# A change to a kernel

A Trainium2 kernel in raw Bass for eight cores. Each change is traced through the code before it is run; then its result is given, and at the end why.

## The inputs

From the reference program:

~~~python
kernel_name = 'mk_seq_postln_d1_jaxref_1024_0453b4'
def setup_inputs(seed: int = 0):
    np.random.seed(seed)
    _w = jnp.asarray
    def _L0_attn_setup():
        import jax, jax.numpy as jnp
        import numpy as np
        D_MODEL = 1024
        N_HEADS = 16
        D_LATENT = 256
        HEAD_DIM = D_MODEL // N_HEADS
        def apply_rope(x):
            B, T, H, D = x.shape
            inv_freq = 1.0 / 10000.0 ** (jnp.arange(0, D, 2, dtype=jnp.float32) / D)
            t = jnp.arange(T, dtype=jnp.float32)
            freqs = t[:, None] * inv_freq[None, :]
            sin_f = jnp.sin(freqs)[None, :, None, :]
            cos_f = jnp.cos(freqs)[None, :, None, :]
            x1, x2 = jnp.split(x, 2, axis=-1)
            return jnp.concatenate([x1 * cos_f - x2 * sin_f, x1 * sin_f + x2 * cos_f], axis=-1)
        key = jax.random.key(seed)
        ks = jax.random.split(key, 10)
        B, T = (4, 4096)
        s = lambda fan_in: 1.0 / np.sqrt(fan_in)
        return {'x': jax.random.normal(ks[0], (B, T, D_MODEL), dtype=jnp.float32), 'Wq': jax.random.normal(ks[1], (D_MODEL, D_MODEL), dtype=jnp.float32) * s(D_MODEL), 'bq': jnp.zeros((D_MODEL,), jnp.float32), 'Wdown': jax.random.normal(ks[2], (D_MODEL, D_LATENT), dtype=jnp.float32) * s(D_MODEL), 'bdown': jnp.zeros((D_LATENT,), jnp.float32), 'Wup': jax.random.normal(ks[3], (D_LATENT, 2 * D_MODEL), dtype=jnp.float32) * s(D_LATENT), 'bup': jnp.zeros((2 * D_MODEL,), jnp.float32), 'Wout': jax.random.normal(ks[4], (D_MODEL, D_MODEL), dtype=jnp.float32) * s(D_MODEL), 'bout': jnp.zeros((D_MODEL,), jnp.float32)}
    _L0_attn_in = _L0_attn_setup()
    def _L0_ffn_setup():
        import jax, jax.numpy as jnp
        import numpy as np
        DIM = 1024
        HIDDEN = 3072
        SCALE = 1.0 / 127.0
        def _dequant(w_int, dtype):
            return w_int.astype(dtype) * jnp.asarray(SCALE, dtype)
        key = jax.random.key(seed)
        k_x, k_g, k_u, k_d = jax.random.split(key, 4)
        x = jax.random.normal(k_x, (4, 2048, DIM), dtype=jnp.float32)
        w_gate = jax.random.randint(k_g, (HIDDEN, DIM), -127, 128, dtype=jnp.int32)
        w_up = jax.random.randint(k_u, (HIDDEN, DIM), -127, 128, dtype=jnp.int32)
        w_down = jax.random.randint(k_d, (DIM, HIDDEN), -127, 128, dtype=jnp.int32)
        return {'x': x, 'w_gate': w_gate, 'w_up': w_up, 'w_down': w_down}
    _L0_ffn_in = _L0_ffn_setup()
    _d = {
        "L0_attn_x": _L0_attn_in["x"],
        "L0_attn_Wq": _L0_attn_in["Wq"],
        "L0_attn_bq": _L0_attn_in["bq"],
        "L0_attn_Wdown": _L0_attn_in["Wdown"],
        "L0_attn_bdown": _L0_attn_in["bdown"],
        "L0_attn_Wup": _L0_attn_in["Wup"],
        "L0_attn_bup": _L0_attn_in["bup"],
        "L0_attn_Wout": _L0_attn_in["Wout"],
        "L0_attn_bout": _L0_attn_in["bout"],
        "L0_ffn_w_gate": _L0_ffn_in["w_gate"],
        "L0_ffn_w_up": _L0_ffn_in["w_up"],
        "L0_ffn_w_down": _L0_ffn_in["w_down"],
    }
    _x0 = _d["L0_attn_x"]
    _d["L0_attn_x"] = jax.random.normal(jax.random.fold_in(jax.random.key(seed), 1), (4, 8192, 1024), dtype=_x0.dtype)
    del _x0
    return _d
~~~

## The kernel

This version passes the check below. Parts that the changes do not touch are left out, as marked.

~~~python
import contextlib
import itertools
import numpy as np
import ml_dtypes
import concourse.bass as bass
import concourse.mybir as mybir
from concourse.bass_utils import run_bass_kernel_spmd
F32 = mybir.dt.float32
BF16 = mybir.dt.bfloat16
I32 = mybir.dt.int32
AF = mybir.ActivationFunctionType
ALU = mybir.AluOpType
AX = mybir.AxisListType
NCORES = 8
D = 1024
NH = 16
HD = 64
DL = 256
FF = 3072
TPC = 4096
ST = 512
NST = TPC // ST
NCH = TPC // 128
NB = 4
NM = FF // 128
EPS = 1e-5
SCL_FF = 1.0 / (127.0 * 127.0)
FIRST = ["L0", "L1"] + [f"K{j}" for j in range(8)] + [f"Q{j}" for j in range(8)]
VALUES = [f"V{m}{n}" for m in range(4) for n in range(2)]
PART = {
    (0, 0): ["L0", "L1", "V00"], (0, 1): ["Q0", "V01"],
# ... lines 32 to 35 left out
PART0 = {
    (0, 0): VALUES, (0, 1): [],
    (1, 0): ["L0", "L1"], (1, 1): ["V00", "V01", "V10", "V11", "Q0", "Q1"],
    (2, 0): ["V20", "V21", "V30", "V31", "Q2"], (2, 1): ["K0", "K1", "K2", "Q3"],
    (3, 0): ["Q4", "K3", "Q5"], (3, 1): ["K4", "K5", "Q6", "K6", "Q7", "K7"],
}
LEAD = 5
def on_act(s, u):
    return {"L": 1, "V": 0, "Q": 2, "K": 0 if s and u in ("K5", "K7") else 2}[u[0]]
def on_dve(s, u):
    return {"L": 0, "V": 1, "Q": 0, "K": 2 - on_act(s, u)}[u[0]]
def build_units():
    units = [(0, u) for u in FIRST]
    span = {}
    for s in range(1, NST):
        for c in range(4):
            for part in range(2):
                a = len(units)
                units += [(0 if s == 1 and c == 0 else s, u) for u in (PART0 if s == 1 else PART)[c, part]]
                span[s - 1, c, part] = (a, len(units))
    act = list(itertools.accumulate(on_act(s, u) for s, u in units))
    dve = list(itertools.accumulate(on_dve(s, u) for s, u in units))
    return units, span, act, dve
def build_nc():
    nc = bass.Bass("TRN2", target_bir_lowering=False)
    xt_d = nc.dram_tensor("xt", [NST, 128, 8 * ST], F32, kind="ExternalInput")
    xr_d = nc.dram_tensor("xr", [TPC, D], F32, kind="ExternalInput")
    wq_d = nc.dram_tensor("wq", [128, 8192], F32, kind="ExternalInput")
    wd_d = nc.dram_tensor("wd", [128, 2048], F32, kind="ExternalInput")
    wupk_d = nc.dram_tensor("wupk", [128, 2048], F32, kind="ExternalInput")
    wupv_d = nc.dram_tensor("wupv", [128, 2048], F32, kind="ExternalInput")
    wout_d = nc.dram_tensor("wout", [128, 8192], F32, kind="ExternalInput")
    wgu_d = nc.dram_tensor("wgu", [NM, 128, 2048], I32, kind="ExternalInput")
    wdn_d = nc.dram_tensor("wdn", [128, NM * 1024], I32, kind="ExternalInput")
    bias_d = nc.dram_tensor("bias", [128, 37], F32, kind="ExternalInput")
    bv_d = nc.dram_tensor("bv", [128, 1024], F32, kind="ExternalInput")
    bo_d = nc.dram_tensor("bo", [128, 1024], F32, kind="ExternalInput")
    odd_d = nc.dram_tensor("odd", [128, 16], I32, kind="ExternalInput")
    y_d = nc.dram_tensor("y", [TPC, D], F32, kind="ExternalOutput")
    v_s = [nc.dram_tensor(f"v_s{i}", [128, 4096], BF16) for i in range(2)]
    x1_s = nc.dram_tensor("x1_s", [TPC, D], BF16)
    wgu_s = nc.dram_tensor("wgu_s", [NM, 128, 2048], BF16)
    units, span, act_upto, dve_upto = build_units()
    NU = len(units)
    place = {(s, u): n for n, (s, u) in enumerate(units)}
    done = [max(place[s, u] for u in FIRST) for s in range(NST)]
# ... lines 82 to 84 left out
    late = contextlib.ExitStack()
    early = contextlib.ExitStack()
    stage = contextlib.ExitStack()
    with ctx:
        def sb(name, shape, dt, where=ctx):
            return where.enter_context(nc.sbuf_tensor(name, shape, dt))
        def sem(name):
            return ctx.enter_context(nc.semaphore(name))
        bias = sb("bias_sb", [128, 37], F32)
        bq, bk, bl, parity = bias[:, 0:16], bias[:, 16:32], bias[:, 32:34], bias[:, 34:36]
# ... lines 95 to 98 left out
        rstd = [sb(f"rstd{i}", [128, 1], F32) for i in range(2)]
        ve = [sb(f"ve{i}", [128, 1], F32) for i in range(2)]
        nmr = [sb(f"nmr{i}", [128, 1], F32) for i in range(2)]
        wgu = [sb(f"wgu{i}", [128, 2048], BF16) for i in range(4)]
        x1t0 = sb("x1t0", [128, 8 * 1024], BF16)
        sil = [sb(f"sil{i}", [128, 512], BF16) for i in range(4)]
        th = [sb(f"th{i}", [128, 512], F32) for i in range(2)]
        qh0 = sb("qh0", [128, 4096], BF16, late)
        kh0 = sb("kh0", [128, 4096], BF16, late)
        xt_f = sb("xt_f", [128, 4096], F32, stage)
        wd_f = sb("wd_f", [128, 2048], F32, stage)
        wupk_f = sb("wupk_f", [128, 2048], F32, stage)
        wq_f = sb("wq_f", [128, 8192], F32, stage)
        stage.close()
        wout = sb("wout_sb", [128, 8192], BF16, late)
        vg = [sb(f"vg{i}", [128, 4096], BF16, late) for i in range(2)]
        xb = [sb(f"xb{i}", [128, 1024], F32, late) for i in range(4)]
        qh = [qh0, sb("qh1", [128, 4096], BF16, late)]
        kh = [kh0, sb("kh1", [128, 4096], BF16, late)]
# ... lines 118 to 124 left out
        pt = [sb(f"pt{i}", [128, 512], BF16, late) for i in range(2)]
        zb = [sb(f"zb{i}", [128, 2048], BF16, late) for i in range(2)]
        ot = [sb(f"ot{i}", [128, 1024], BF16, late) for i in range(2)]
        x1b = [sb(f"x1b{i}", [128, 1024], BF16, late) for i in range(2)]
        bo = sb("bo_sb", [128, 1024], F32, late)
        wq = sb("wq_sb", [128, 8192], BF16, early)
        wd = sb("wd_sb", [128, 2048], BF16, early)
        wupk = sb("wupk_sb", [128, 2048], BF16, early)
        wupv = sb("wupv_sb", [128, 2048], BF16, early)
        bv = sb("bv_sb", [128, 1024], F32, early)
        xt = [sb(f"xt{i}", [128, 8 * ST], BF16, early) for i in range(2)]
        lat = sb("lat", [128, 2 * ST], BF16, early)
        vst = sb("vst", [128, 4096], BF16, early)
# ... lines 138 to 147 left out
        sp_ = ctx.enter_context(nc.psum_tensor("sp", [128, 2048], F32))
        pj = [ctx.enter_context(nc.psum_tensor(f"pj{i}", [128, 512], F32)) for i in range(4)]
        c_ld, bv_ld, bo_ld = sem("c_ld"), sem("bv_ld"), sem("bo_ld")
        xt0_ld = [sem(f"xt0_ld{c}") for c in range(8)]
        wd_ld, wk_ld = [sem(f"wd_ld{i}") for i in range(2)], [sem(f"wk_ld{i}") for i in range(2)]
        wq_ld = [sem(f"wq_ld{j}") for j in range(8)]
        wv_ld, wo_ld = sem("wv_ld"), sem("wo_ld")
        xt_ld = [sem(f"xt_ld{i}") for i in range(2)]
        xr_ld = [sem(f"xr_ld{i}") for i in range(4)]
        v_st, v_ld = sem("v_st"), [sem(f"v_ld{i}") for i in range(2)]
# ... lines 158 to 161 left out
        x1t_ld = [sem(f"x1t_ld{i}") for i in range(2)]
        x1r_ld = [sem(f"x1r_ld{i}") for i in range(3)]
        y_st = [sem(f"y_st{i}") for i in range(3)]
        dve_cast = sem("dve_cast")
        pe_ring, pe_s, pe_av, pe_o = sem("pe_ring"), sem("pe_s"), sem("pe_av"), sem("pe_o")
        act_ring, dve_ring = sem("act_ring"), sem("dve_ring")
        act_pk, dve_pk, dve_max, dve_sub = sem("act_pk"), sem("dve_pk"), sem("dve_max"), sem("dve_sub")
        act_exp, dve_sum, dve_rec, dve_wz = sem("act_exp"), sem("dve_sum"), sem("dve_rec"), sem("dve_wz")
        pool_pr, dve_pt, dve_z, act_ot = sem("pool_pr"), sem("dve_pt"), sem("dve_z"), sem("act_ot")
        pool_zero, pool_xb = sem("pool_zero"), sem("pool_xb")
# ... lines 172 to 174 left out
        dve_h, pe_dn, dve_r2, act_y = sem("dve_h"), sem("pe_dn"), sem("dve_r2"), sem("act_y")
        spg = sp_[:, :].rearrange("p (n c t) -> p n c t", n=16, t=2)
        def sync_prog(sp):
            sp.dma_start(wd_f[:, 0:1024], wd_d[:, 0:1024]).then_inc(wd_ld[0], 16)
            for c in range(8):
                sp.dma_start(xt_f[:, c * ST:(c + 1) * ST], xt_d[0, :, c * ST:(c + 1) * ST]).then_inc(xt0_ld[c], 16)
            sp.dma_start(wd_f[:, 1024:2048], wd_d[:, 1024:2048]).then_inc(wd_ld[1], 16)
            for i in range(2):
                sp.dma_start(wupk_f[:, 1024 * i:1024 * (i + 1)],
                             wupk_d[:, 1024 * i:1024 * (i + 1)]).then_inc(wk_ld[i], 16)
            for j in range(8):
                sp.dma_start(wq_f[:, j * 1024:(j + 1) * 1024], wq_d[:, j * 1024:(j + 1) * 1024]).then_inc(wq_ld[j], 16)
            def rows(j):
                sp.dma_start(xb[j % 4][:, :], xr_d[128 * j:128 * (j + 1), :]).then_inc(xr_ld[j % 4], 16)
            def values_out(s):
                sp.wait_ge(dve_ring, dve_upto[vdone[s]])
                sp.dma_start(v_s[s % 2][:, :], vst[:, :]).then_inc(v_st, 16)
            def values_in(s):
                sp.wait_ge(v_st, 16 * (s + 1))
                if s >= 2:
                    sp.wait_ge(pe_av, 8 * (s - 1))
                sp.dma_start(vg[s % 2][:, :].rearrange("p (i e) -> p i e", i=16),
                             bass.AP(v_s[s % 2], 0, [[256, 128], [32768, 16], [1, 256]])).then_inc(v_ld[s % 2], 16)
            def gate_up(n):
                sp.dma_start(wgu[n % 4][:, :], wgu_s[n % NM, :, :]).then_inc(wgu_ld[n % 4], 16)
            sp.wait_ge(dve_cast, 20)
            for j in range(4):
                rows(j)
            values_out(0)
            values_in(0)
            for k in range(NCH + 3):
                s, c = divmod(k, 4)
                if c == 3 and s + 1 < NST:
# ... lines 208 to 213 left out
                        x1_st[(k - 3) % 2], 16)
                    if k + 1 < NCH:
                        rows(k + 1)
                if k == 13:
                    sp.wait_ge(x1_st[0], 16 * 4)
                    sp.wait_ge(x1_st[1], 16 * 4)
                    x1_block(sp, 0)
# ... lines 221 to 251 left out
        def x1_block(sp, b):
            if b >= 2:
                sp.wait_ge(pe_gu, 4 * NM * (b - 1))
            for q in range(2):
                t0 = 1024 * b + 512 * q
                sp.dma_start_transpose(
                    x1t[b % 2][:, :].rearrange("p (c t) -> p c t", c=8)[:, :, 512 * q:512 * q + 512],
                    x1_s[t0:t0 + 512, :]).then_inc(x1t_ld[b % 2], 16)
        def y_store(sp, n):
            sp.wait_ge(act_y, n + 1)
            sp.dma_start(y_d[128 * n:128 * (n + 1), :], yb[n % 3][:, :]).then_inc(y_st[n % 3], 16)
        def gpsimd_prog(gp):
            gp.memset(zb[0][:, :], 0.0).then_inc(pool_zero, 1)
            gp.memset(zb[1][:, :], 0.0).then_inc(pool_zero, 1)
            gp.wait_ge(dve_cast, 17)
            gp.dma_start(wupv[:, :], wupv_d[:, :]).then_inc(wv_ld, 16)
            gp.dma_start(bv[:, :], bv_d[:, :]).then_inc(bv_ld, 16)
            gp.dma_start(xt[1][:, :], xt_d[1, :, :]).then_inc(xt_ld[1], 16)
            gp.dma_start(bo[:, :], bo_d[:, :]).then_inc(bo_ld, 16)
            gp.dma_start(wout[:, :], wout_d[:, :]).then_inc(wo_ld, 16)
            gp.wait_ge(c_ld, 32)
            def norm(j):
                gp.wait_ge(dve_mv, j + 1)
                if j >= 2:
                    if j - 2 < NCH:
                        gp.wait_ge(act_x1, j - 1)
                    else:
                        gp.wait_ge(act_y, j - 1 - NCH)
                gp.tensor_scalar_add(ve[j % 2][:, :], mv[j % 2][:, 1:2], EPS).then_inc(pool_ve, 1)
                gp.wait_ge(pool_ve, j + 1)
                gp.tensor_tensor(rstd[j % 2][:, :], ve[j % 2][:, :], mhalf, ALU.pow).then_inc(pool_rs, 1)
                gp.wait_ge(pool_rs, j + 1)
                gp.tensor_scalar(nmr[j % 2][:, :], mv[j % 2][:, 0:1], -1.0, rstd[j % 2][:, :],
                                 ALU.mult, ALU.mult).then_inc(pool_nm, 1)
            for k in range(NCH + 3):
                s, c = divmod(k, 4)
                if k < NCH and c == 0 and s + 2 < NST:
                    gp.wait_ge(pe_ring, xdone[s] + 1)
                    gp.dma_start(xt[s % 2][:, :], xt_d[s + 2, :, :]).then_inc(xt_ld[s % 2], 16)
                if 2 <= k < 2 + NM:
                    gp.dma_start(wgu_s[k - 2, :, :], wgu_d[k - 2, :, :]).then_inc(wgu_cv, 16)
                if k >= 3:
                    norm(k - 3)
                if k < NCH:
                    gp.wait_ge(dve_wz, k + 1)
                    if k >= 2:
                        gp.wait_ge(dve_pt, k - 1)
                    gp.tensor_mul(
                        pr[k % 2][:, :].rearrange("p (n t g) -> p n t g", n=16, t=2),
                        ex[k % 2][:, :].rearrange("p (n g) -> p n g", n=16).unsqueeze(2).broadcast_to([128, 16, 2, 16]),
                        wz[k % 2][:, :].rearrange("p (n t) -> p n t", n=16).unsqueeze(3).broadcast_to([128, 16, 2, 16]),
                    ).then_inc(pool_pr, 1)
                    if k == 0:
                        gp.wait_ge(bo_ld, 16)
                    gp.wait_ge(xr_ld[k % 4], 16 * (k // 4 + 1))
                    gp.tensor_add(xb[k % 4][:, :], xb[k % 4][:, :], bo[:, :]).then_inc(pool_xb, 1)
            gp.wait_ge(pe_o, 2 * NCH)
            gp.wait_ge(act_x1, NCH)
            gp.wait_ge(x1_st[0], 16 * (NCH // 2))
            gp.wait_ge(x1_st[1], 16 * (NCH // 2))
            for i in range(12):
                gp.wait_ge(pe_gu, 4 * (LEAD + i))
                gp.dma_start(wdn[:, 2048 * i:2048 * (i + 1)], wdn_d[:, 2048 * i:2048 * (i + 1)]).then_inc(wdn_ld, 16)
            for j in range(NCH, 2 * NCH):
                norm(j)
        banks = [[sp_[:, 512 * i:512 * (i + 1)] for i in range(4)], [p[:, :] for p in pj]]
        def tensor_prog(pe):
            def unit(n):
                s, u = units[n]
                out = pj[n % 4]
                if n >= 4:
                    pe.wait_ge(act_ring, act_upto[n - 4])
                    if dve_upto[n - 4]:
                        pe.wait_ge(dve_ring, dve_upto[n - 4])
                if u == "L0" and s:
                    pe.wait_ge(xt_ld[s % 2], 16 * ((s + 1) // 2 if s % 2 else s // 2))
                if u[0] == "L":
                    m = int(u[1])
                    if s == 0 and m == 1:
                        pe.wait_ge(dve_cast, 10)
                    for c in range(8):
                        if s == 0 and m == 0:
                            pe.wait_ge(dve_cast, c + 2)
                        mm = pe.matmul(out[:, :], wd[:, m * 1024 + c * 128:m * 1024 + (c + 1) * 128],
                                       xt[s % 2][:, c * ST:(c + 1) * ST], start=(c == 0), stop=(c == 7))
                elif u[0] == "V":
                    m, half = int(u[1]), int(u[2])
                    pe.wait_ge(act_ring, act_upto[place[s, "L1"]])
                    if s == 0:
                        pe.wait_ge(wv_ld, 16)
                    for c in range(2):
                        mm = pe.matmul(out[:, :], lat[:, c * ST + m * 128:c * ST + (m + 1) * 128],
                                       wupv[:, c * 1024 + half * 512:c * 1024 + (half + 1) * 512],
                                       start=(c == 0), stop=(c == 1))
                else:
                    j, nc_ = int(u[1]), 8 if u[0] == "Q" else 2
                    w, src = (wq, xt[s % 2]) if u[0] == "Q" else (wupk, lat)
                    if s == 0:
                        pe.wait_ge(dve_cast, 13 + j if u[0] == "Q" else 11 + j // 4)
                    if u[0] == "K":
                        pe.wait_ge(act_ring, act_upto[place[s, "L1"]])
                    for par in range(2):
                        for c in range(nc_):
                            x4 = src[:, c * ST:(c + 1) * ST].rearrange("p (k z r) -> p z k r", k=4, z=2)
                            a = (j * nc_ + c) * 128 + 64 * par
                            for z in range(2):
                                mm = pe.matmul(out[64 * z:64 * z + 64, 256 * par:256 * (par + 1)], w[:, a:a + 64],
                                               x4[:, z], start=(c == 0), stop=(c == nc_ - 1))
                mm.then_inc(pe_ring, 1)
            def gate_up(n, i, bank):
                up, t = divmod(i, 2)
                for c in range(8):
                    mm = pe.matmul(bank[i], wgu[n % 4][:, up * 1024 + c * 128:up * 1024 + (c + 1) * 128],
                                   x1t[n // NM % 2][:, c * 1024 + 512 * t:c * 1024 + 512 * (t + 1)],
                                   start=(c == 0), stop=(c == 7))
                mm.then_inc(pe_gu, 1)
            def lead(m, i):
                if m == 0 and i == 0:
                    pe.wait_ge(x1t_ld[0], 32)
                    pe.wait_ge(act_ring, act_upto[-1])
                    pe.wait_ge(dve_ring, dve_upto[-1])
                if i == 0:
                    pe.wait_ge(wgu_ld[m % 4], 16 * (m // 4 + 1))
                if m:
                    pe.wait_ge(dve_ga if i < 2 else dve_h, 2 * (m - 1) + i % 2 + 1)
                gate_up(m, i, banks[1])
            for n in range(len(FIRST)):
                unit(n)
            for k in range(NCH + 2):
                s, c = divmod(k, 4)
                if k < NCH:
                    pe.wait_ge(act_ring, act_upto[done[s]])
                    if dve_upto[done[s]]:
                        pe.wait_ge(dve_ring, dve_upto[done[s]])
                    if k >= 1:
                        pe.wait_ge(act_pk, 4 * k)
                        pe.wait_ge(dve_pk, 4 * k)
                    if k >= 3:
# ... lines 390 to 392 left out
                    for g in range(8):
                        for hf in range(2):
                            a = (8 * c + g) * 128
                            mm = pe.matmul(sp_[:, (8 * hf + g) * 128:(8 * hf + g + 1) * 128],
                                           qh[s % 2][64 * hf:64 * hf + 64, a:a + 128],
                                           kh[s % 2][64 * hf:64 * hf + 64, a:a + 128], start=True, stop=True)
                    mm.then_inc(pe_s, 1)
                if (s, c, 0) in span:
                    for n in range(*span[s, c, 0]):
# ... lines 402 to 405 left out
                if 1 <= k <= NCH:
# ... lines 407 to 416 left out
                    for hf in range(2):
                        for g in range(8):
                            i8 = 8 * hf + g
                            for par in range(2):
                                mm = pe.matmul(
                                    sp_[64 * par:64 * par + 64, 1024 + 512 * hf + 64 * g:1024 + 512 * hf + 64 * (g + 1)],
                                    vg[sj % 2][:, i8 * 256 + cj * 64:i8 * 256 + cj * 64 + 64],
                                    z4[:, i8, :, 16 * par:16 * par + 16], start=True, stop=True)
                        mm.then_inc(pe_av, 1)
                if k >= 2:
                    j = k - 2
                    if j == 0:
                        pe.wait_ge(wo_ld, 16)
                    if k < NCH:
                        pe.wait_ge(act_pk, 4 * (k + 1))
                        pe.wait_ge(dve_pk, 4 * (k + 1))
                    if j >= 1:
# ... lines 434 to 478 left out
        def head_of(buf, par, j):
            return buf[:, :].rearrange("p (m e) -> p m e", e=32)[:, :, 16 * par + 2 * j:16 * par + 2 * j + 2]
        def head_in(bank, par):
            return bank[:, 256 * par:256 * (par + 1)].rearrange("p (m e) -> p m e", e=2)
        def scalar_prog(act):
# ... lines 484 to 487 left out
            def unit(n):
                s, u = units[n]
                if u[0] == "V":
                    return
                act.wait_ge(pe_ring, n + 1)
                if u[0] == "L":
                    m = int(u[1])
                    if s and m == 0:
                        act.wait_ge(pe_ring, max(done[s - 1], vdone[s - 1]) + 1)
                    act.activation(lat[:, m * ST:(m + 1) * ST], pj[n % 4][:, :], AF.Identity,
                                   bias=bl[:, m:m + 1]).then_inc(act_ring, 1)
                    return
                j = int(u[1])
                if j == 0 and s >= 2:
                    act.wait_ge(pe_s, 4 * (s - 1))
                buf, b_ = (kh, bk) if u[0] == "K" else (qh, bq)
                for par in range(on_act(s, u)):
                    act.activation(head_of(buf[s % 2], par, j), head_in(pj[n % 4], par), AF.Identity,
                                   bias=b_[:, 8 * par + j:8 * par + j + 1]).then_inc(act_ring, 1)
            def tanh(m, t):
                act.wait_ge(pe_gu, 4 * m + t + 1)
                if m:
                    act.wait_ge(dve_h, 2 * (m - 1) + t + 1)
                act.activation(th[t][:, :], banks[1][t], AF.Tanh, scale=0.5 / 127.0).then_inc(act_th, 1)
            for n in range(len(FIRST)):
                unit(n)
            for k in range(NCH + 3):
                s, c = divmod(k, 4)
                part = [n for n in range(*span[s, c, 0])] if (s, c, 0) in span else []
                if k < NCH:
# ... lines 518 to 520 left out
                    for q in range(4):
                        act.activation(s1[k % 2][32 * q:32 * q + 32, :].rearrange("p (n g) -> p n g", n=16),
                                       spg[32 * q:32 * q + 32, :, 16 * q:16 * q + 16, 0],
                                       AF.Copy).then_inc(act_pk, 1)
                    first = [n for n in part if units[n][1][0] != "V"][:1]
                    for n in first:
# ... lines 527 to 531 left out
                    for n in part:
                        if n not in first:
                            unit(n)
                if k - (NCH - 4) in range(LEAD):
                    for t in range(2):
                        tanh(k - (NCH - 4), t)
                if 1 <= k <= NCH:
# ... lines 539 to 541 left out
                    for hf in range(2):
                        act.wait_ge(pe_av, 2 * j + hf + 1)
                        act.activation(
                            ot[j % 2][:, :].rearrange("p (j z m e) -> p z m j e", j=8, z=2, e=2)[:, hf],
                            sp_[:, 1024 + 512 * hf:1024 + 512 * (hf + 1)].rearrange("p (m j e) -> p m j e", j=8, e=2),
                            AF.Copy).then_inc(act_ot, 1)
                if k >= 3:
                    j = k - 3
# ... lines 550 to 572 left out
                    act.activation(yb[n % 3][:, :], yb[n % 3][:, :], AF.Identity, bias=nmr[j % 2][:, :],
                                   scale=rstd[j % 2][:, :]).then_inc(act_y, 1)
        def vector_prog(v):
            pieces = ([(wd_ld[0], wd, wd_f, 0, 1024)]
                      + [(xt0_ld[c], xt[0], xt_f, c * ST, (c + 1) * ST) for c in range(8)]
                      + [(wd_ld[1], wd, wd_f, 1024, 2048)]
                      + [(wk_ld[i], wupk, wupk_f, 1024 * i, 1024 * (i + 1)) for i in range(2)]
                      + [(wq_ld[j], wq, wq_f, 1024 * j, 1024 * (j + 1)) for j in range(8)])
            for landed, dst, src, a, b in pieces:
                v.wait_ge(landed, 16)
                v.tensor_copy(dst[:, a:b], src[:, a:b]).then_inc(dve_cast, 1)
            v.wait_ge(c_ld, 32)
            v.wait_ge(bv_ld, 16)
            def unit(n):
                s, u = units[n]
                if not on_dve(s, u):
                    return
                if u[0] == "V":
                    m, half = int(u[1]), int(u[2])
                    if s and m == 0 and half == 0:
                        v.wait_ge(v_st, 16 * s)
                    v.wait_ge(pe_ring, n + 1)
                    v.tensor_add(
                        vst[:, :].rearrange("p (g m d) -> p g m d", g=16, m=4)[:, 8 * half:8 * half + 8, m, :],
                        pj[n % 4][:, :].rearrange("p (g d) -> p g d", g=8),
                        bv[:, 512 * half:512 * (half + 1)].rearrange("p (g d) -> p g d", g=8)).then_inc(dve_ring, 1)
                    return
                j = int(u[1])
                if s >= 2:
                    v.wait_ge(pe_s, 4 * (s - 1))
                v.wait_ge(pe_ring, n + 1)
                for par in range(2):
                    v.tensor_scalar(head_of(kh[s % 2], par, j), head_in(pj[n % 4], par),
                                    bk[:, 8 * par + j:8 * par + j + 1], None, ALU.add).then_inc(dve_ring, 1)
            def norm(j, src):
                for i in range(2):
                    v.wait_ge(dve_res if j < NCH else dve_r2, 2 * (j % NCH) + i + 1)
                    if j >= 2:
                        v.wait_ge(dve_mv, j - 1)
                    v.bn_stats(st6[j % 2][:, 6 * i:6 * i + 6], src[:, 512 * i:512 * (i + 1)]).then_inc(dve_bn, 1)
                v.wait_ge(dve_bn, 2 * j + 2)
                if j >= 2:
                    v.wait_ge(pool_nm, j - 1)
                v.bn_aggr(mv[j % 2][:, :], st6[j % 2][:, :]).then_inc(dve_mv, 1)
            def lead(m, t):
                v.wait_ge(act_th, 2 * m + t + 1)
                v.scalar_tensor_tensor(th[t][:, :], th[t][:, :], 1.0, banks[1][t], ALU.add, ALU.mult).then_inc(dve_ga, 1)
                v.wait_ge(dve_ga, 2 * m + t + 1)
                v.wait_ge(pe_gu, 4 * m + 2 + t + 1)
                if m == 0:
                    v.wait_ge(pe_s, NCH - 4)
                v.scalar_tensor_tensor(h[:, m * 1024 + 512 * t:m * 1024 + 512 * (t + 1)], th[t][:, :], 0.5 / 127.0,
                                       banks[1][2 + t], ALU.mult, ALU.mult).then_inc(dve_h, 1)
            v.wait_ge(pool_zero, 2)
            for k in range(NCH + 3):
                s, c = divmod(k, 4)
                i = k % 2
                if k < NCH:
                    s3 = s1[i][:, :].rearrange("p (n g) -> p n g", n=16)
                    e3 = ex[i][:, :].rearrange("p (n g) -> p n g", n=16)
                    for q in range(4):
                        v.wait_ge(act_pk, 4 * k + q + 1)
                        v.copy_predicated(s3[32 * q:32 * q + 32],
                                          odd[32 * q:32 * q + 32, :].unsqueeze(1).broadcast_to([32, 16, 16]),
                                          spg[32 * q:32 * q + 32, :, 16 * q:16 * q + 16, 1]).then_inc(dve_pk, 1)
                    v.wait_ge(dve_pk, 4 * (k + 1))
                    v.tensor_reduce(mx[i][:, :], s3, AX.X, ALU.max).then_inc(dve_max, 1)
                    v.wait_ge(dve_max, k + 1)
                    v.tensor_sub(s3, s3, mx[i][:, :].unsqueeze(2).broadcast_to([128, 16, 16])).then_inc(dve_sub, 1)
                    if (s, c, 0) in span:
                        for n in range(*span[s, c, 0]):
                            unit(n)
                if k >= 3:
                    norm(k - 3, xb[(k - 3) % 4])
                if k < NCH:
                    v.wait_ge(act_exp, k + 1)
                    v.tensor_reduce(sm[i][:, :], e3, AX.X, ALU.add).then_inc(dve_sum, 1)
                    v.wait_ge(dve_sum, k + 1)
                    v.reciprocal(rz[i][:, :], sm[i][:, :]).then_inc(dve_rec, 1)
# ... lines 652 to 654 left out
                    v.tensor_mul(wz[i][:, :].rearrange("p (n t) -> p n t", n=16),
                                 rz[i][:, :].unsqueeze(2).broadcast_to([128, 16, 2]),
                                 parity.unsqueeze(1).broadcast_to([128, 16, 2])).then_inc(dve_wz, 1)
                if k - (NCH - 4) in range(LEAD):
                    for t in range(2):
                        lead(k - (NCH - 4), t)
                if k < NCH:
                    v.wait_ge(pool_pr, k + 1)
                    if k >= 2:
                        v.wait_ge(dve_z, 4 * (k - 1))
                    v.transpose(pt[i][:, :], pr[i][:, :]).then_inc(dve_pt, 1)
                if 2 <= k < NCH + 2:
                    j = k - 2
                    v.wait_ge(pool_xb, j + 1)
                    for n in range(2):
                        v.wait_ge(pe_o, 2 * j + n + 1)
                        v.tensor_add(xb[j % 4][:, 512 * n:512 * (n + 1)], sp_[:, 512 * n:512 * (n + 1)],
                                     xb[j % 4][:, 512 * n:512 * (n + 1)]).then_inc(dve_res, 1)
                if k < NCH:
                    v.wait_ge(dve_pt, k + 1)
                    if k >= 2:
                        v.wait_ge(pe_av, 2 * (k - 1))
                    for q in range(4):
                        v.tensor_copy(
                            zb[i][32 * q:32 * q + 32, :].rearrange("p (n e) -> p n e", n=16)[:, :, 32 * q:32 * q + 32],
                            pt[i][32 * q:32 * q + 32, :].rearrange("p (n e) -> p n e", n=16)).then_inc(dve_z, 1)
                    if (s, c, 1) in span:
                        for n in range(*span[s, c, 1]):
                            unit(n)
# ... lines 684 to 717 left out
def _lhsT_pieces(W):
    K, M = W.shape
    kc, mt = K // 128, M // 128
    return np.ascontiguousarray(
        W.reshape(kc, 128, mt, 128).transpose(1, 2, 0, 3).reshape(128, mt * kc * 128))
def _rhs_pieces(W):
    K, N = W.shape
    return np.ascontiguousarray(W.reshape(K // 128, 128, N).transpose(1, 0, 2).reshape(128, K // 128 * N))
def kernel(L0_attn_x, L0_attn_Wq, L0_attn_bq, L0_attn_Wdown, L0_attn_bdown,
# ... lines 727 to 736 left out
    bo = np.asarray(L0_attn_bout, dtype=np.float32)
# ... lines 738 to 745 left out
    bk = np.ascontiguousarray(bu3[:, :HD]).reshape(D)
    bv = np.ascontiguousarray(bu3[order, HD:]).reshape(D)
    bias = np.zeros((128, 37), dtype=np.float32)
    for half in range(2):
# ... lines 750 to 760 left out
    common = dict(
        wq=_lhsT_pieces(Wq), wd=_lhsT_pieces(Wd), wupk=_lhsT_pieces(wk), wupv=_rhs_pieces(wv),
        wout=_rhs_pieces(Wo), wgu=wgu, wdn=_rhs_pieces(np.ascontiguousarray(wdn.T)),
        bias=bias, bv=np.ascontiguousarray(np.tile(bv[None, :], (128, 1))),
        bo=np.ascontiguousarray(np.tile(bo[None, :], (128, 1))), odd=odd,
# ... lines 766 to 781 left out
~~~

## The check

Each version is built for the chip and then run in the instruction-level simulator with its race detector on. The run must end, and the outputs must be finite and agree with the reference within bounds. A version can fail by a data race, a semaphore race, a deadlock, NaN or inf, wrong values, a read of memory that it has not written, or a refusal by the build. The simulator fills memory that was never written with NaN and refuses most reads of bytes that still belong to an earlier tile.

## Change 1, to the kernel above

~~~diff
--- before.py
+++ after.py
@@ -25,7 +25,7 @@
 NM = FF // 128
 EPS = 1e-5
 SCL_FF = 1.0 / (127.0 * 127.0)
-FIRST = ["L0", "L1"] + [f"K{j}" for j in range(8)] + [f"Q{j}" for j in range(8)]
+FIRST = [f"Q{j}" for j in range(8)] + ["L0", "L1"] + [f"K{j}" for j in range(8)]
 VALUES = [f"V{m}{n}" for m in range(4) for n in range(2)]
 PART = {
     (0, 0): ["L0", "L1", "V00"], (0, 1): ["Q0", "V01"],
@@ -40,10 +40,8 @@
     (3, 0): ["Q4", "K3", "Q5"], (3, 1): ["K4", "K5", "Q6", "K6", "Q7", "K7"],
 }
 LEAD = 5
-def on_act(s, u):
-    return {"L": 1, "V": 0, "Q": 2, "K": 0 if s and u in ("K5", "K7") else 2}[u[0]]
-def on_dve(s, u):
-    return {"L": 0, "V": 1, "Q": 0, "K": 2 - on_act(s, u)}[u[0]]
+def on_act(u):
+    return {"L": 1, "V": 0, "Q": 2, "K": 2}[u[0]]
 def build_units():
     units = [(0, u) for u in FIRST]
     span = {}
@@ -53,8 +51,8 @@
                 a = len(units)
                 units += [(0 if s == 1 and c == 0 else s, u) for u in (PART0 if s == 1 else PART)[c, part]]
                 span[s - 1, c, part] = (a, len(units))
-    act = list(itertools.accumulate(on_act(s, u) for s, u in units))
-    dve = list(itertools.accumulate(on_dve(s, u) for s, u in units))
+    act = list(itertools.accumulate(on_act(u) for _, u in units))
+    dve = list(itertools.accumulate(u[0] == "V" for _, u in units))
     return units, span, act, dve
 def build_nc():
     nc = bass.Bass("TRN2", target_bir_lowering=False)
@@ -85,6 +83,7 @@
     late = contextlib.ExitStack()
     early = contextlib.ExitStack()
     stage = contextlib.ExitStack()
+    stage0 = contextlib.ExitStack()
     with ctx:
         def sb(name, shape, dt, where=ctx):
             return where.enter_context(nc.sbuf_tensor(name, shape, dt))
@@ -99,6 +98,8 @@
         rstd = [sb(f"rstd{i}", [128, 1], F32) for i in range(2)]
         ve = [sb(f"ve{i}", [128, 1], F32) for i in range(2)]
         nmr = [sb(f"nmr{i}", [128, 1], F32) for i in range(2)]
+        wupv_f = sb("wupv_f", [128, 2048], F32, stage0)
+        stage0.close()
         wgu = [sb(f"wgu{i}", [128, 2048], BF16) for i in range(4)]
         x1t0 = sb("x1t0", [128, 8 * 1024], BF16)
         sil = [sb(f"sil{i}", [128, 512], BF16) for i in range(4)]
@@ -148,10 +149,12 @@
         sp_ = ctx.enter_context(nc.psum_tensor("sp", [128, 2048], F32))
         pj = [ctx.enter_context(nc.psum_tensor(f"pj{i}", [128, 512], F32)) for i in range(4)]
         c_ld, bv_ld, bo_ld = sem("c_ld"), sem("bv_ld"), sem("bo_ld")
-        xt0_ld = [sem(f"xt0_ld{c}") for c in range(8)]
+        xt0_ld = [sem(f"xt0_ld{c}") for c in range(4)]
+        xt1_ld = [sem(f"xt1_ld{i}") for i in range(2)]
         wd_ld, wk_ld = [sem(f"wd_ld{i}") for i in range(2)], [sem(f"wk_ld{i}") for i in range(2)]
         wq_ld = [sem(f"wq_ld{j}") for j in range(8)]
-        wv_ld, wo_ld = sem("wv_ld"), sem("wo_ld")
+        wv_ld = [sem(f"wv_ld{i}") for i in range(2)]
+        wo_ld = [sem(f"wo_ld{j}") for j in range(8)]
         xt_ld = [sem(f"xt_ld{i}") for i in range(2)]
         xr_ld = [sem(f"xr_ld{i}") for i in range(4)]
         v_st, v_ld = sem("v_st"), [sem(f"v_ld{i}") for i in range(2)]
@@ -162,7 +165,7 @@
         x1t_ld = [sem(f"x1t_ld{i}") for i in range(2)]
         x1r_ld = [sem(f"x1r_ld{i}") for i in range(3)]
         y_st = [sem(f"y_st{i}") for i in range(3)]
-        dve_cast = sem("dve_cast")
+        dve_cast, pool_cast, act_cast = sem("dve_cast"), sem("pool_cast"), sem("act_cast")
         pe_ring, pe_s, pe_av, pe_o = sem("pe_ring"), sem("pe_s"), sem("pe_av"), sem("pe_o")
         act_ring, dve_ring = sem("act_ring"), sem("dve_ring")
         act_pk, dve_pk, dve_max, dve_sub = sem("act_pk"), sem("dve_pk"), sem("dve_max"), sem("dve_sub")
@@ -175,15 +178,20 @@
         dve_h, pe_dn, dve_r2, act_y = sem("dve_h"), sem("pe_dn"), sem("dve_r2"), sem("act_y")
         spg = sp_[:, :].rearrange("p (n c t) -> p n c t", n=16, t=2)
         def sync_prog(sp):
-            sp.dma_start(wd_f[:, 0:1024], wd_d[:, 0:1024]).then_inc(wd_ld[0], 16)
-            for c in range(8):
-                sp.dma_start(xt_f[:, c * ST:(c + 1) * ST], xt_d[0, :, c * ST:(c + 1) * ST]).then_inc(xt0_ld[c], 16)
-            sp.dma_start(wd_f[:, 1024:2048], wd_d[:, 1024:2048]).then_inc(wd_ld[1], 16)
-            for i in range(2):
-                sp.dma_start(wupk_f[:, 1024 * i:1024 * (i + 1)],
-                             wupk_d[:, 1024 * i:1024 * (i + 1)]).then_inc(wk_ld[i], 16)
+            for c in range(4):
+                sp.dma_start(xt_f[:, c * 1024:(c + 1) * 1024], xt_d[0, :, c * 1024:(c + 1) * 1024]).then_inc(xt0_ld[c], 16)
             for j in range(8):
                 sp.dma_start(wq_f[:, j * 1024:(j + 1) * 1024], wq_d[:, j * 1024:(j + 1) * 1024]).then_inc(wq_ld[j], 16)
+            for landed, dst, src in ((wd_ld, wd_f, wd_d), (wk_ld, wupk_f, wupk_d), (wv_ld, wupv_f, wupv_d)):
+                for i in range(2):
+                    sp.dma_start(dst[:, 1024 * i:1024 * (i + 1)], src[:, 1024 * i:1024 * (i + 1)]).then_inc(landed[i], 16)
+            sp.dma_start(bv[:, :], bv_d[:, :]).then_inc(bv_ld, 16)
+            sp.wait_ge(dve_cast, 16)
+            for i, dst in enumerate((wd_f, wupk_f)):
+                sp.dma_start(dst[:, :], xt_d[1, :, 2048 * i:2048 * (i + 1)]).then_inc(xt1_ld[i], 16)
+            for j in range(8):
+                sp.dma_start(wq_f[:, j * 1024:(j + 1) * 1024], wout_d[:, j * 1024:(j + 1) * 1024]).then_inc(wo_ld[j], 16)
+            sp.dma_start(bo[:, :], bo_d[:, :]).then_inc(bo_ld, 16)
             def rows(j):
                 sp.dma_start(xb[j % 4][:, :], xr_d[128 * j:128 * (j + 1), :]).then_inc(xr_ld[j % 4], 16)
             def values_out(s):
@@ -197,11 +205,12 @@
                              bass.AP(v_s[s % 2], 0, [[256, 128], [32768, 16], [1, 256]])).then_inc(v_ld[s % 2], 16)
             def gate_up(n):
                 sp.dma_start(wgu[n % 4][:, :], wgu_s[n % NM, :, :]).then_inc(wgu_ld[n % 4], 16)
-            sp.wait_ge(dve_cast, 20)
+            values_out(0)
+            sp.wait_ge(pool_cast, 4)
+            values_in(0)
             for j in range(4):
+                sp.wait_ge(act_cast, j + 1)
                 rows(j)
-            values_out(0)
-            values_in(0)
             for k in range(NCH + 3):
                 s, c = divmod(k, 4)
                 if c == 3 and s + 1 < NST:
@@ -214,7 +223,7 @@
                         x1_st[(k - 3) % 2], 16)
                     if k + 1 < NCH:
                         rows(k + 1)
-                if k == 13:
+                if k == NCH - 8:
                     sp.wait_ge(x1_st[0], 16 * 4)
                     sp.wait_ge(x1_st[1], 16 * 4)
                     x1_block(sp, 0)
@@ -263,12 +272,11 @@
         def gpsimd_prog(gp):
             gp.memset(zb[0][:, :], 0.0).then_inc(pool_zero, 1)
             gp.memset(zb[1][:, :], 0.0).then_inc(pool_zero, 1)
-            gp.wait_ge(dve_cast, 17)
-            gp.dma_start(wupv[:, :], wupv_d[:, :]).then_inc(wv_ld, 16)
-            gp.dma_start(bv[:, :], bv_d[:, :]).then_inc(bv_ld, 16)
-            gp.dma_start(xt[1][:, :], xt_d[1, :, :]).then_inc(xt_ld[1], 16)
-            gp.dma_start(bo[:, :], bo_d[:, :]).then_inc(bo_ld, 16)
-            gp.dma_start(wout[:, :], wout_d[:, :]).then_inc(wo_ld, 16)
+            for i, src in enumerate((wd_f, wupk_f)):
+                gp.wait_ge(xt1_ld[i], 16)
+                for c in range(2):
+                    a = 2048 * i + 1024 * c
+                    gp.tensor_copy(xt[1][:, a:a + 1024], src[:, 1024 * c:1024 * (c + 1)]).then_inc(pool_cast, 1)
             gp.wait_ge(c_ld, 32)
             def norm(j):
                 gp.wait_ge(dve_mv, j + 1)
@@ -290,8 +298,14 @@
                     gp.dma_start(xt[s % 2][:, :], xt_d[s + 2, :, :]).then_inc(xt_ld[s % 2], 16)
                 if 2 <= k < 2 + NM:
                     gp.dma_start(wgu_s[k - 2, :, :], wgu_d[k - 2, :, :]).then_inc(wgu_cv, 16)
-                if k >= 3:
-                    norm(k - 3)
+                if 1 <= k <= NCH:
+                    j = k - 1
+                    if j == 0:
+                        gp.wait_ge(bo_ld, 16)
+                    gp.wait_ge(xr_ld[j % 4], 16 * (j // 4 + 1))
+                    if k < NCH:
+                        gp.wait_ge(act_pk, 4 * k + 1)
+                    gp.tensor_add(xb[j % 4][:, :], xb[j % 4][:, :], bo[:, :]).then_inc(pool_xb, 1)
                 if k < NCH:
                     gp.wait_ge(dve_wz, k + 1)
                     if k >= 2:
@@ -301,10 +315,8 @@
                         ex[k % 2][:, :].rearrange("p (n g) -> p n g", n=16).unsqueeze(2).broadcast_to([128, 16, 2, 16]),
                         wz[k % 2][:, :].rearrange("p (n t) -> p n t", n=16).unsqueeze(3).broadcast_to([128, 16, 2, 16]),
                     ).then_inc(pool_pr, 1)
-                    if k == 0:
-                        gp.wait_ge(bo_ld, 16)
-                    gp.wait_ge(xr_ld[k % 4], 16 * (k // 4 + 1))
-                    gp.tensor_add(xb[k % 4][:, :], xb[k % 4][:, :], bo[:, :]).then_inc(pool_xb, 1)
+                if k >= 3:
+                    norm(k - 3)
             gp.wait_ge(pe_o, 2 * NCH)
             gp.wait_ge(act_x1, NCH)
             gp.wait_ge(x1_st[0], 16 * (NCH // 2))
@@ -323,22 +335,22 @@
                     pe.wait_ge(act_ring, act_upto[n - 4])
                     if dve_upto[n - 4]:
                         pe.wait_ge(dve_ring, dve_upto[n - 4])
-                if u == "L0" and s:
-                    pe.wait_ge(xt_ld[s % 2], 16 * ((s + 1) // 2 if s % 2 else s // 2))
+                if u == "L0" and s == 1:
+                    pe.wait_ge(pool_cast, 4)
+                elif u == "L0" and s:
+                    pe.wait_ge(xt_ld[s % 2], 16 * (s // 2))
                 if u[0] == "L":
                     m = int(u[1])
-                    if s == 0 and m == 1:
-                        pe.wait_ge(dve_cast, 10)
+                    if s == 0:
+                        pe.wait_ge(dve_cast, 13 + m)
                     for c in range(8):
-                        if s == 0 and m == 0:
-                            pe.wait_ge(dve_cast, c + 2)
                         mm = pe.matmul(out[:, :], wd[:, m * 1024 + c * 128:m * 1024 + (c + 1) * 128],
                                        xt[s % 2][:, c * ST:(c + 1) * ST], start=(c == 0), stop=(c == 7))
                 elif u[0] == "V":
                     m, half = int(u[1]), int(u[2])
                     pe.wait_ge(act_ring, act_upto[place[s, "L1"]])
                     if s == 0:
-                        pe.wait_ge(wv_ld, 16)
+                        pe.wait_ge(dve_cast, 18)
                     for c in range(2):
                         mm = pe.matmul(out[:, :], lat[:, c * ST + m * 128:c * ST + (m + 1) * 128],
                                        wupv[:, c * 1024 + half * 512:c * 1024 + (half + 1) * 512],
@@ -347,7 +359,7 @@
                     j, nc_ = int(u[1]), 8 if u[0] == "Q" else 2
                     w, src = (wq, xt[s % 2]) if u[0] == "Q" else (wupk, lat)
                     if s == 0:
-                        pe.wait_ge(dve_cast, 13 + j if u[0] == "Q" else 11 + j // 4)
+                        pe.wait_ge(dve_cast, 5 + j if u[0] == "Q" else 15 + j // 4)
                     if u[0] == "K":
                         pe.wait_ge(act_ring, act_upto[place[s, "L1"]])
                     for par in range(2):
@@ -381,8 +393,6 @@
                 s, c = divmod(k, 4)
                 if k < NCH:
                     pe.wait_ge(act_ring, act_upto[done[s]])
-                    if dve_upto[done[s]]:
-                        pe.wait_ge(dve_ring, dve_upto[done[s]])
                     if k >= 1:
                         pe.wait_ge(act_pk, 4 * k)
                         pe.wait_ge(dve_pk, 4 * k)
@@ -426,7 +436,7 @@
                 if k >= 2:
                     j = k - 2
                     if j == 0:
-                        pe.wait_ge(wo_ld, 16)
+                        pe.wait_ge(act_cast, 8)
                     if k < NCH:
                         pe.wait_ge(act_pk, 4 * (k + 1))
                         pe.wait_ge(dve_pk, 4 * (k + 1))
@@ -501,7 +511,9 @@
                 if j == 0 and s >= 2:
                     act.wait_ge(pe_s, 4 * (s - 1))
                 buf, b_ = (kh, bk) if u[0] == "K" else (qh, bq)
-                for par in range(on_act(s, u)):
+                if u == "Q0" and s == 1:
+                    act.wait_ge(act_cast, 8)
+                for par in range(2):
                     act.activation(head_of(buf[s % 2], par, j), head_in(pj[n % 4], par), AF.Identity,
                                    bias=b_[:, 8 * par + j:8 * par + j + 1]).then_inc(act_ring, 1)
             def tanh(m, t):
@@ -532,6 +544,11 @@
                     for n in part:
                         if n not in first:
                             unit(n)
+                    if k == 0:
+                        for j in range(8):
+                            act.wait_ge(wo_ld[j], 16)
+                            act.activation(wout[:, j * 1024:(j + 1) * 1024], wq_f[:, j * 1024:(j + 1) * 1024],
+                                           AF.Copy).then_inc(act_cast, 1)
                 if k - (NCH - 4) in range(LEAD):
                     for t in range(2):
                         tanh(k - (NCH - 4), t)
@@ -573,11 +590,11 @@
                     act.activation(yb[n % 3][:, :], yb[n % 3][:, :], AF.Identity, bias=nmr[j % 2][:, :],
                                    scale=rstd[j % 2][:, :]).then_inc(act_y, 1)
         def vector_prog(v):
-            pieces = ([(wd_ld[0], wd, wd_f, 0, 1024)]
-                      + [(xt0_ld[c], xt[0], xt_f, c * ST, (c + 1) * ST) for c in range(8)]
-                      + [(wd_ld[1], wd, wd_f, 1024, 2048)]
+            pieces = ([(xt0_ld[c], xt[0], xt_f, c * 1024, (c + 1) * 1024) for c in range(4)]
+                      + [(wq_ld[j], wq, wq_f, 1024 * j, 1024 * (j + 1)) for j in range(8)]
+                      + [(wd_ld[i], wd, wd_f, 1024 * i, 1024 * (i + 1)) for i in range(2)]
                       + [(wk_ld[i], wupk, wupk_f, 1024 * i, 1024 * (i + 1)) for i in range(2)]
-                      + [(wq_ld[j], wq, wq_f, 1024 * j, 1024 * (j + 1)) for j in range(8)])
+                      + [(wv_ld[i], wupv, wupv_f, 1024 * i, 1024 * (i + 1)) for i in range(2)])
             for landed, dst, src, a, b in pieces:
                 v.wait_ge(landed, 16)
                 v.tensor_copy(dst[:, a:b], src[:, a:b]).then_inc(dve_cast, 1)
@@ -585,25 +602,16 @@
             v.wait_ge(bv_ld, 16)
             def unit(n):
                 s, u = units[n]
-                if not on_dve(s, u):
+                if u[0] != "V":
                     return
-                if u[0] == "V":
-                    m, half = int(u[1]), int(u[2])
-                    if s and m == 0 and half == 0:
-                        v.wait_ge(v_st, 16 * s)
-                    v.wait_ge(pe_ring, n + 1)
-                    v.tensor_add(
-                        vst[:, :].rearrange("p (g m d) -> p g m d", g=16, m=4)[:, 8 * half:8 * half + 8, m, :],
-                        pj[n % 4][:, :].rearrange("p (g d) -> p g d", g=8),
-                        bv[:, 512 * half:512 * (half + 1)].rearrange("p (g d) -> p g d", g=8)).then_inc(dve_ring, 1)
-                    return
-                j = int(u[1])
-                if s >= 2:
-                    v.wait_ge(pe_s, 4 * (s - 1))
+                m, half = int(u[1]), int(u[2])
+                if s and m == 0 and half == 0:
+                    v.wait_ge(v_st, 16 * s)
                 v.wait_ge(pe_ring, n + 1)
-                for par in range(2):
-                    v.tensor_scalar(head_of(kh[s % 2], par, j), head_in(pj[n % 4], par),
-                                    bk[:, 8 * par + j:8 * par + j + 1], None, ALU.add).then_inc(dve_ring, 1)
+                v.tensor_add(
+                    vst[:, :].rearrange("p (g m d) -> p g m d", g=16, m=4)[:, 8 * half:8 * half + 8, m, :],
+                    pj[n % 4][:, :].rearrange("p (g d) -> p g d", g=8),
+                    bv[:, 512 * half:512 * (half + 1)].rearrange("p (g d) -> p g d", g=8)).then_inc(dve_ring, 1)
             def norm(j, src):
                 for i in range(2):
                     v.wait_ge(dve_res if j < NCH else dve_r2, 2 * (j % NCH) + i + 1)
@@ -639,9 +647,6 @@
                     v.tensor_reduce(mx[i][:, :], s3, AX.X, ALU.max).then_inc(dve_max, 1)
                     v.wait_ge(dve_max, k + 1)
                     v.tensor_sub(s3, s3, mx[i][:, :].unsqueeze(2).broadcast_to([128, 16, 16])).then_inc(dve_sub, 1)
-                    if (s, c, 0) in span:
-                        for n in range(*span[s, c, 0]):
-                            unit(n)
                 if k >= 3:
                     norm(k - 3, xb[(k - 3) % 4])
                 if k < NCH:
@@ -655,6 +660,9 @@
                     v.tensor_mul(wz[i][:, :].rearrange("p (n t) -> p n t", n=16),
                                  rz[i][:, :].unsqueeze(2).broadcast_to([128, 16, 2]),
                                  parity.unsqueeze(1).broadcast_to([128, 16, 2])).then_inc(dve_wz, 1)
+                    if (s, c, 0) in span:
+                        for n in range(*span[s, c, 0]):
+                            unit(n)
                 if k - (NCH - 4) in range(LEAD):
                     for t in range(2):
                         lead(k - (NCH - 4), t)
@@ -663,21 +671,22 @@
                     if k >= 2:
                         v.wait_ge(dve_z, 4 * (k - 1))
                     v.transpose(pt[i][:, :], pr[i][:, :]).then_inc(dve_pt, 1)
-                if 2 <= k < NCH + 2:
-                    j = k - 2
-                    v.wait_ge(pool_xb, j + 1)
-                    for n in range(2):
+                for n in range(2):
+                    if 2 <= k < NCH + 2:
+                        j = k - 2
+                        v.wait_ge(pool_xb, j + 1)
                         v.wait_ge(pe_o, 2 * j + n + 1)
                         v.tensor_add(xb[j % 4][:, 512 * n:512 * (n + 1)], sp_[:, 512 * n:512 * (n + 1)],
                                      xb[j % 4][:, 512 * n:512 * (n + 1)]).then_inc(dve_res, 1)
+                    if k < NCH:
+                        v.wait_ge(dve_pt, k + 1)
+                        if k >= 2:
+                            v.wait_ge(pe_av, 2 * (k - 1))
+                        for q in range(2 * n, 2 * n + 2):
+                            v.tensor_copy(
+                                zb[i][32 * q:32 * q + 32, :].rearrange("p (n e) -> p n e", n=16)[:, :, 32 * q:32 * q + 32],
+                                pt[i][32 * q:32 * q + 32, :].rearrange("p (n e) -> p n e", n=16)).then_inc(dve_z, 1)
                 if k < NCH:
-                    v.wait_ge(dve_pt, k + 1)
-                    if k >= 2:
-                        v.wait_ge(pe_av, 2 * (k - 1))
-                    for q in range(4):
-                        v.tensor_copy(
-                            zb[i][32 * q:32 * q + 32, :].rearrange("p (n e) -> p n e", n=16)[:, :, 32 * q:32 * q + 32],
-                            pt[i][32 * q:32 * q + 32, :].rearrange("p (n e) -> p n e", n=16)).then_inc(dve_z, 1)
                     if (s, c, 1) in span:
                         for n in range(*span[s, c, 1]):
                             unit(n)
~~~

### Trace

1. Hunks, in order.
- `FIRST` becomes Q, L, K. `on_act(u)` gives K two ACT steps, and `dve` counts only V.
- `wupv_f` (8 KiB) is staged and released under `wgu`.
- Semaphores: `xt0_ld` x4, new `xt1_ld`, `wv_ld` x2, `wo_ld` x8, `pool_cast`, `act_cast`.
- `sync_prog`: new load order, then xt tile 1 into `wd_f`/`wupk_f` and wout into `wq_f`; `rows` now waits on `act_cast`; `x1_block` 0 moves to k=24.
- `gpsimd_prog`: casts `xt[1]`; the bias add comes first and `norm` last.
- `tensor_prog`: new `dve_cast` numbers, and the `dve_ring` wait before the scores goes.
- `scalar_prog`: K on both parities, wout casts at k=0.
- `vector_prog`: new `pieces`; part-0 units move from after `tensor_sub` to after `dve_wz`; zb copies are interleaved with the residual adds.

2. Cast counts. `pieces` are xt 1..4, wq 5..12, wd 13..14, wupk 15..16, wupv 17..18. Q waits `5 + j` (wq piece j), L waits `13 + m`, K waits `15 + j // 4` (256 columns per j, 1024 per piece), V waits 18. Each number names its last needed piece.

3. Overlays. After `stage.close()`, `wout` (16 KiB) sits on `xt_f`, `vg[0]` on `wd_f`, `vg[1]` on `wupk_f`, `xb[0..3]` on `wq_f` columns 0..4095, and `qh[1]`, `kh[1]` on the rest. Is a staging buffer overwritten before its read ends? The reload waits `dve_cast, 16`, past all reads of `wd_f`, `wupk_f` and `wq_f`. `values_in(0)` follows `pool_cast, 4`, and `rows(j)` follows `act_cast, j + 1`. The first `qh[1]` write, Q0 at s=1, carries `act.wait_ge(act_cast, 8)`. `wout` is written after scores that depend on every xt cast. These are ordered.

4. `wupv_f` lies under `wgu[0]` and `wgu[1]`. The wgu load path is partly left out. `wgu_s` is first written by Pool at k=2, after `dve_wz` for k=1, hence after all 18 casts. Nothing printed breaks this.

5. xt counters. Tile 1 no longer increments `xt_ld[1]`, so tile 3 is its first increment. PE waits `16 * (s // 2)`: s=2 gives 16, s=3 gives 16, s=7 gives 48. These match. `xdone` is defined in left-out lines, so its fit with the new `FIRST` order cannot be checked.

6. Pool's added `act_pk, 4 * k + 1` at k=1 waits for 5, a step-1 ACT copy that needs only the scores of k=1. The scores need `act_pk` 4 and `dve_pk` 4. Pool does not block those, so there is no cycle.

7. The moved DVE units are next. Old order in step k: max, sub, units, norm, `v.wait_ge(act_exp, k + 1)`. New order: max, sub, norm, `act_exp` wait, sum, reciprocal, `dve_wz`, units. Which parties wait on the V units of part 0? PE does, through `pe.wait_ge(dve_ring, dve_upto[n - 4])`. ACT may too, through a unit behind them: `first = [n for n in part if units[n][1][0] != "V"][:1]` is the first non-V unit of the part.

8. Unit numbers: `FIRST` 0..17; (0,0) holds V 18..25; (1,0) L0, L1 are 26, 27; (1,1) V00, V01, V10, V11, Q0, Q1 are 28..33; (2,0) V20, V21, V30, V31, Q2 are 34..38.

9. k=0. Part 0 is all V, so `first` is empty and ACT runs the exponential. DVE passes `act_exp, 1`, writes `dve_wz` and reaches units 18..25, releasing PE four slots behind. ACT then casts wout. This step finishes. At k=1, `first` is L0 (26), whose slot predecessor 22 was drained at k=0. It proceeds, and part 1 drains 28..31 on DVE, so `dve_ring` reaches 8 + 4 = 12.

10. k=2, span[0, 2, 0] = (34, 39). `first` = [38], Q2. ACT's unit opens with `act.wait_ge(pe_ring, n + 1)`, that is 39. PE issues 34 (needs 30), 35 (31), 36 (32, Q0 on ACT) and 37 (33, Q1 on ACT). Unit 38 needs `dve_upto[34]` = 13, the drain of V20.

11. DVE in k=2 does max and sub, has no norm yet, then stands at `v.wait_ge(act_exp, 3)`. V20 is drained only after `dve_wz`, further down the same in-order stream. So `dve_ring` stays at 12.

12. Where does ACT raise `act_exp` to 3? The exponential itself is left out. It reads the values after `tensor_sub` of the same step. The printed gap begins directly in the body of `for n in first:` and ends at `for n in part: if n not in first`. The second loop skips Q2, so the gap's first line has to run Q2, with the exponential after that loop. The residual uncertainty is only the unseen text.

13. The cycle: ACT waits `pe_ring` 39 for Q2; PE waits `dve_ring` 13 for V20; DVE waits `act_exp` 3; ACT issues that exponential behind Q2. The Trainium skill describes the ScalarE and VectorE queues as strict FIFO, so neither can step round its blocked instruction. In the old order V20 was drained before the `act_exp` wait, which is what kept this open.

14. The remaining places, briefly. The zb copies still raise `dve_z` by four per step, and each half re-waits `dve_pt` and `pe_av`. The dropped DVE K path takes its `dve_ring` counts with it, since `dve` now counts V alone. `x1_block` 0 at k=24 precedes `lead` at k=28. Removing the `dve_ring` wait before the scores leaves K and Q covered by `act_ring`.

15. Weighing: no earlier fault is shown on the printed lines. The cycle at k=2 holds on every schedule, given that the exponential follows Q2 on ACT. The forecast is a hang in the third step, with the four engines stopped behind `act_exp`, `pe_ring` and `dve_ring`.

Verdict before the run: it deadlocks (chance of passing: 8 in 100).

### Result

The version deadlocked.

~~~text
DeadlockException: Deadlock detected!
simulate(): machine quiescent with 5 timeline(s) still parked — deadlock:
  Core 0: DVE waits for ACT, ACT waits for PE, PE waits for DVE.
  Core 0: DVE is stuck at I-13994 (EventSemaphore, just before kernel.py:654): act_exp (Sem169) is 2 and must be >= 3. ACT I-12350 (Activation, kernel.py:543) would add 1, but comes 5 instructions after I-12345, where ACT is stuck; 29 more instructions would add to it.
  Core 0: ACT is stuck at I-12345 (EventSemaphore, just before kernel.py:517): pe_ring (Sem159) is 38 and must be >= 39. PE I-1934 (Matmult, kernel.py:370) would add 1, but comes 32 instructions after I-1902, where PE is stuck; 169 more instructions would add to it.
  Core 0: PE is stuck at I-1902 (EventSemaphore, just before kernel.py:370): dve_ring (Sem164) is 12 and must be >= 13. DVE I-14002 (TensorTensor, kernel.py:611) would add 1, but comes 8 instructions after I-13994, where DVE is stuck; 51 more instructions would add to it.
  Core 0: SP is stuck at I-90 (EventSemaphore, just before kernel.py:199): dve_ring (Sem164) is 12 and must be >= 16. DVE I-14002 (TensorTensor, kernel.py:611) would add 1, but comes 8 instructions after I-13994, where DVE is stuck; 51 more instructions would add to it.
  Core 0: PL is stuck at I-572 (EventSemaphore, just before kernel.py:313): dve_wz (Sem172) is 2 and must be >= 3. DVE I-14000 (TensorTensor, kernel.py:660) would add 1, but comes 6 instructions after I-13994, where DVE is stuck; 29 more instructions would add to it.
~~~

## Trying a fix

Steps 10 to 13 found it: ACT stands at `pe_ring` 38 of 39 for Q2, PE at `dve_ring` 12 of 13 for V20, DVE at `act_exp` 2 of 3. The moved part-0 loop set it off; V drains must precede that `act_exp` wait.

~~~diff
--- before.py
+++ after.py
@@ -648,4 +648,7 @@
                     v.wait_ge(dve_max, k + 1)
                     v.tensor_sub(s3, s3, mx[i][:, :].unsqueeze(2).broadcast_to([128, 16, 16])).then_inc(dve_sub, 1)
+                    if (s, c, 0) in span:
+                        for n in range(*span[s, c, 0]):
+                            unit(n)
                 if k >= 3:
                     norm(k - 3, xb[(k - 3) % 4])
@@ -661,7 +664,4 @@
                                  rz[i][:, :].unsqueeze(2).broadcast_to([128, 16, 2]),
                                  parity.unsqueeze(1).broadcast_to([128, 16, 2])).then_inc(dve_wz, 1)
-                    if (s, c, 0) in span:
-                        for n in range(*span[s, c, 0]):
-                            unit(n)
                 if k - (NCH - 4) in range(LEAD):
                     for t in range(2):
~~~

DVE now drains V20 before it waits for `act_exp` 3, so PE reaches unit 38 and ACT gets past Q2. The drain needs only `pe_ring`, whose producers do not wait for the same step's exponential. The order of drains, and so every `dve_ring` count, stays. The remaining risk is a fault hidden so far, chiefly whether the left-out `xdone` covers L0 and L1 now that they follow Q7. The early steps ran without such a message, which favours a pass. Chance of passing: 77 in 100.

The patched version passed the check.

The pass confirms that the cycle is gone and that the check finds no fault behind it, `xdone` included; the patched version was not run on a chip. The patch cures the fault and gives up the later place of the part-0 drains. By the printed code, a place after `norm` and before the `act_exp` wait would also serve; it was not run. "V drains must precede" is too broad: at k=0 none needed to, and at k=2 only V20's did, since unit 38 needs the slot of unit 34. "The drain needs only `pe_ring`" holds for V20; V00 at s of 1 or more also waits for `v_st`. "Whose producers do not wait for the same step's exponential" is false for V00 in part (0, 0): its matmul waits for the ACT drain of L1, which comes after that step's exponential, because `first` holds only L0. This closes no cycle as long as the exponential, which is in left-out lines, needs from DVE only the `tensor_sub` that stands before the drains; the run that passed agrees.

## Why change 1 failed

The rule comes from code and message: each engine runs its own stream in order, so a drain that frees a ring slot cannot stand behind a wait whose signal needs that slot. The Trainium skill's page on PSUM calls the ScalarE and VectorE queues strict FIFO, so a chip would hang too (not run). In the original kernel the part-0 drains came right after `tensor_sub`, which protected these lines.

The trace in hindsight. The forecast before the first run was right, and steps 10 to 13 decided it. Step 12 inferred the exponential's place from left-out lines; I-12350, five instructions behind the stuck I-12345, settles that.

Step 15's "the four engines" names none of them and is incomplete. Four timelines do stand behind those three semaphores: DVE, ACT and PE, which form the cycle, and SP behind `dve_ring`. A fifth, PL, is parked behind `dve_wz`, which the step leaves out.

Step 5's doubt about `xdone` concerns left-out lines. The first run stopped at k=2; the patched version ran to the end and passed, so the check found no fault there. The trace named no second fault, and none showed.

To carry over. When a drain moves behind a wait on another engine, follow the slot ring: check whether the unit which that engine must finish before signalling needs a slot that only the moved drain frees, taking the units in listed order.
